# A change to a kernel

A Trainium2 kernel in Tile. Each change is traced through the code before it is run; then its result is given, and at the end why.

## The inputs

The reference program's inputs, by name, type and shape:

~~~text
L0_attn_x: float32 [16, 512, 128]
L0_attn_Wq: float32 [128, 128]
L0_attn_bq: float32 [128]
L0_attn_Wk: float32 [128, 128]
L0_attn_bk: float32 [128]
L0_attn_Wv: float32 [128, 128]
L0_attn_bv: float32 [128]
L0_attn_Wo: float32 [128, 128]
L0_attn_bo: float32 [128]
L0_ffn_gate_w: float32 [8, 128]
L0_ffn_w1: float32 [8, 512, 128]
L0_ffn_w2: float32 [8, 128, 512]
L0_ffn_w3: float32 [8, 512, 128]
~~~

## The kernel

This version passes the check below.

~~~python
import math
from contextlib import ExitStack
import concourse.bass as bass
import concourse.tile as tile
from concourse import mybir
from concourse._compat import with_exitstack
from concourse.masks import make_identity
F32 = mybir.dt.float32
F32R = mybir.dt.float32r
BF16 = mybir.dt.bfloat16
AF = mybir.ActivationFunctionType
ALU = mybir.AluOpType
AX = mybir.AxisListType
P = 128
NHEADS = 16
DK = 8
NG = 4
HR = 32
NPC = 3
HV = 32
GROUPS = (3, 4, 4, 3, 2)
SPG = max(GROUPS)
BIG = 3.0e38
LEAD = 21
LN_EPS = 1e-5
DEN_MIN = 1e-9
JITTER2 = 0.02
@with_exitstack
def post_ln_layer(
    ctx: ExitStack,
    tc: tile.TileContext,
    x: bass.AP,
    wqT: bass.AP,
    bq: bass.AP,
    wkT: bass.AP,
    bk: bass.AP,
    wvT: bass.AP,
    bv: bass.AP,
    woT: bass.AP,
    bo: bass.AP,
    gateT: bass.AP,
    w1T: bass.AP,
    w2T: bass.AP,
    w3T: bass.AP,
    out: bass.AP,
):
    nc = tc.nc
    B, L, D = x.shape
    E, F = w1T.shape[1], w1T.shape[2]
    NT = L // P
    NFC = F // P
    SCALE = 1.0 / math.sqrt(DK)
    assert D == P and L == 512 and NT == 4
    const = ctx.enter_context(tc.tile_pool(name="const", bufs=1))
    work = ctx.enter_context(tc.tile_pool(name="work", bufs=2))
    small = ctx.enter_context(tc.tile_pool(name="small", bufs=2))
    ps = ctx.enter_context(tc.tile_pool(name="ps", bufs=1, space=bass.MemoryType.PSUM))
    group = ctx.enter_context(tc.tile_pool(name="group", bufs=3))
    dram = ctx.enter_context(tc.tile_pool(name="dram", bufs=2, space=bass.MemoryType.DRAM))
    banks = ps.tile([P, 8, 512], F32, name="banks")
    SCORES, MAXIMA, HIDDEN, ELSE, AV = 0, 2, 4, 6, 7
    freed = {k: 0 for k in range(AV)}
    held = []
    shared = [True]
    dealt = [0]
    def age(*ks):
        return min(dealt[0] - freed[k] if k in freed else -1 for k in ks)
    def take(k):
        del freed[k]
        return k
    def release(*ks):
        for k in ks:
            assert k not in freed
            freed[k] = dealt[0]
    def take_pair(home):
        if shared[0] and (home != HIDDEN or AV in freed):
            home = max((SCORES, MAXIMA, HIDDEN), key=lambda k: age(k, k + 1))
        k = home
        return take(k), take(k + 1)
    def pair(ks):
        return banks[:, ks[0] : ks[1] + 1, :]
    def one(dtype=F32):
        def worth(k):
            return age(k, k ^ 1) - 800 if k < ELSE else min(age(k), 800)
        k = max((k for k in sorted(freed) if shared[0] or k >= ELSE), key=worth)
        held.append(take(k))
        bank = banks[:, k, :]
        return bank if dtype == F32 else bank.bitcast(dtype)
    def mm(out, lhsT, rhs, start=True, stop=True):
        nc.tensor.matmul(out, lhsT, rhs, start=start, stop=stop)
        dealt[0] += 2 * rhs.shape[-1]
    class Counted:
        ISSUE = 150
        walked = 0
        def __getattr__(self, name):
            op = getattr(nc.vector, name)
            def counted(*args, **kwargs):
                wide = max(a[:].free_size() for a in args if hasattr(a, "shape"))
                self.walked += wide * (7 if name == "reciprocal" else 1) + self.ISSUE
                return op(*args, **kwargs)
            return counted
    dve = Counted()
    def turned(out, src, identity):
        nc.tensor.transpose(out, src, identity)
        dealt[0] += P
    ident = const.tile([P, P], F32, name="ident")
    make_identity(nc, ident)
    xts = {}
    def load_x(b):
        xt = work.tile([P, NT, D], F32, tag="xt", name=f"xt{b}")
        nc.sync.dma_start(xt, x[b].rearrange("(p t) d -> p t d", t=NT))
        xts[b] = xt
    load_x(0)
    dense = const.tile([P, 4, D], F32, name="dense")
    for i, w in enumerate((wqT, wkT, wvT, woT)):
        nc.sync.dma_start(dense[:, i, :], w)
    gate = const.tile([P, E], F32, name="gate")
    nc.sync.dma_start(gate, gateT)
    bvb = const.tile([P, D], F32, name="bvb")
    nc.sync.dma_start(bvb, bv.partition_broadcast(P))
    bob = const.tile([P, D], F32, name="bob")
    nc.sync.dma_start(bob, bo.partition_broadcast(P))
    bqk = const.tile([P, 2], F32, name="bqk")
    for i, bias in enumerate((bq, bk)):
        nc.sync.dma_start(bqk[:, i : i + 1], bias.rearrange("(d o) -> d o", o=1))
    NOPS = 3
    qts, kts, mts = [], [], []
    for i in range(NOPS):
        qts.append(const.tile([P, 2, L], F32R, name=f"qt{i}"))
        kts.append(const.tile([P, 2, L], F32R, name=f"kt{i}"))
        mts.append(const.tile([P, 2, L], BF16, name=f"mt{i}"))
    ones_b = const.tile([P, P], BF16, name="ones_b")
    nc.gpsimd.memset(ones_b, 1.0)
    ident_b = const.tile([P, P], BF16, name="ident_b")
    dve.tensor_copy(ident_b, ident)
    keymask = const.tile([P, 1], F32, name="keymask")
    dve.memset(keymask, 1.0)
    dve.memset(keymask[0:1, :], 0.0)
    vaugs = []
    for i in range(2):
        va = const.tile([P, NT, NHEADS, HV], F32, name=f"vaug{i}")
        nc.gpsimd.memset(va, 0.0)
        nc.gpsimd.memset(va[:, :, :, 16:18], 2.0)
        dve.tensor_scalar(
            va[:, 0, :, 17:18], va[:, 0, :, 17:18], keymask, None, ALU.mult
        )
        vaugs.append(va)
    revidx = const.tile([P, E], F32, name="revidx")
    for e in range(E):
        dve.memset(revidx[:, e : e + 1], float(E - e))
    mhalf = const.tile([P, NT], F32, name="mhalf")
    dve.memset(mhalf, -0.5)
    WROW = 2 * F + NFC * D
    wcat = dram.tile([E * P, WROW], F32, name="wcat")
    def concat_weights(e, part):
        rows = wcat.rearrange("(e p) c -> p e c", p=P)
        w = (w1T, w3T, w2T.rearrange("p e c d -> p e (c d)"))[part]
        nc.sync.dma_start(rows[:, e, part * F : (part + 1) * F], w[:, e, :])
    def tiles_of(cap):
        return 2 * cap // P + E - 1
    CAP = SPG * L
    JT = CAP // P
    KT = tiles_of(CAP)
    ZW = 260
    before = const.tile([P, P], F32, name="before")
    nc.gpsimd.memset(before, 1.0)
    nc.gpsimd.affine_select(
        before, before, pattern=[[1, P]], compare_op=ALU.is_gt, fill=0.0, base=0,
        channel_multiplier=-1,
    )
    zeros = const.tile([P, ZW], F32, name="zeros")
    nc.gpsimd.memset(zeros, 0.0)
    ones = const.tile([P, P], F32, name="ones")
    nc.gpsimd.memset(ones, 1.0)
    ones8 = const.tile([P, E], F32, name="ones8")
    dve.memset(ones8, 1.0)
    zero8 = const.tile([P, E], F32, name="zero8")
    dve.memset(zero8, 0.0)
    edge = const.tile([P, JT], F32, name="edge")
    for j in range(JT):
        dve.memset(edge[:, j : j + 1], float(j * P))
    kidx = const.tile([P, KT], F32, name="kidx")
    for k in range(KT):
        dve.memset(kidx[:, k : k + 1], float(k))
    pidx_i = const.tile([P, 1], mybir.dt.int32, name="pidx_i")
    nc.gpsimd.iota(pidx_i, pattern=[[0, 1]], base=0, channel_multiplier=1)
    pidx = const.tile([P, 1], F32, name="pidx")
    dve.tensor_copy(pidx, pidx_i)
    def transposed(dst, src_tiles):
        for t, s in enumerate(src_tiles):
            turned(dst[:, t * P : (t + 1) * P], s, ident)
    XW = D + 2
    YROWS = SPG * NT * P * 2
    token = const.tile([P, SPG, NT], F32, name="token")
    dve.tensor_scalar_mul(token[:, 0, 0:1], pidx, float(2 * NT))
    for t in range(1, NT):
        dve.tensor_scalar_add(token[:, 0, t : t + 1], token[:, 0, 0:1], float(2 * t))
    for i in range(1, SPG):
        dve.tensor_scalar_add(token[:, i, :], token[:, 0, :], float(i * P * NT * 2))
    nobody = const.tile([P, KT], F32, name="nobody")
    dve.tensor_scalar(nobody, kidx, float(P), float(YROWS), ALU.mult, ALU.add)
    dve.tensor_scalar_add(nobody, nobody, pidx)
    def layernorm(dst, z, tag):
        st = small.tile([P, NT, 6], F32, tag="lnst", name=f"lnst{tag}")
        mv = small.tile([P, NT, 2], F32, tag="lnmv", name=f"lnmv{tag}")
        for t in range(NT):
            dve.bn_stats(st[:, t, :], z[:, t, :])
            yield MORE
        for t in range(NT):
            dve.bn_aggr(mv[:, t, :], st[:, t, :])
        rs = small.tile([P, NT], F32, tag="lnrs", name=f"lnrs{tag}")
        dve.tensor_scalar_add(rs, mv[:, :, 1], LN_EPS)
        nc.gpsimd.tensor_tensor(rs, rs, mhalf, ALU.pow)
        yield REST
        yield None
        off = small.tile([P, NT], F32, tag="lnoff", name=f"lnoff{tag}")
        dve.scalar_tensor_tensor(off, mv[:, :, 0], -1.0, rs, ALU.mult, ALU.mult)
        for t in range(NT):
            if t > 0:
                yield TURN
            nc.scalar.activation(
                dst[:, t, 0:D], z[:, t, :], AF.Identity, bias=off[:, t : t + 1],
                scale=rs[:, t : t + 1],
            )
    ONE = "one"
    PAIR = "pair"
    TURN = "turn"
    POOL = "pool"
    NOW = "now"
    REST = "rest"
    LONG = "long"
    MORE = "more"
    SCORE = 680
    qkrows, xTs, vas, xbs, nms, oTs = {}, {}, {}, {}, {}, {}
    def project(b):
        xt = xts[b]
        yield ONE
        pt = one()
        transposed(pt, [xt[:, t, :] for t in range(NT)])
        xT = work.tile([P, L], F32, tag="xT", name=f"xT{b}")
        nc.scalar.copy(xT, pt)
        xTs[b] = xT
        qkrows[b] = [
            dram.tile([NHEADS, HR, L], F32, tag=f"{n}row", name=f"{n}row{b}") for n in "qk"
        ]
        for i, rows in enumerate(qkrows[b]):
            yield ONE
            qk = one()
            mm(qk, dense[:, i, :], xT)
            hi = work.tile([P, L], F32R, tag=f"hi{i}", name=f"hi{i}_{b}", bufs=1)
            nc.scalar.activation(hi, qk, AF.Identity, bias=bqk[:, i : i + 1])
            lo = work.tile([P, L], F32R, tag=f"lo{i}", name=f"lo{i}_{b}", bufs=1)
            dve.scalar_tensor_tensor(
                lo, qk, bqk[:, i : i + 1], hi.bitcast(F32), ALU.add, ALU.subtract
            )
            for r, src in enumerate(((hi, lo, lo, hi), (hi, lo, hi, lo))[i]):
                nc.sync.dma_start(rows[:, DK * r : DK * r + DK, :], src.bitcast(F32))
    def values(b):
        yield ONE
        xt, xT = xts.pop(b), xTs.pop(b)
        xb = work.tile([P, NT, D], F32, tag="xb", name=f"xb{b}", bufs=3)
        nc.gpsimd.tensor_tensor(
            xb, xt, bob.unsqueeze(1).to_broadcast([P, NT, D]), ALU.add
        )
        va = vaugs[b % 2]
        for h in range(2):
            if h == 1:
                yield LONG
            pv, ts = one(), slice(2 * h, 2 * h + 2)
            for t in range(2):
                mm(
                    pv[:, t * D : (t + 1) * D], xT[:, (2 * h + t) * P : (2 * h + t + 1) * P],
                    dense[:, 2, :],
                )
            dve.tensor_tensor(
                va[:, ts, :, 0:DK],
                pv[:, 0 : 2 * D].rearrange("p (t h d) -> p t h d", t=2, d=DK),
                bvb.rearrange("p (h d) -> p h d", d=DK).unsqueeze(1).to_broadcast([P, 2, NHEADS, DK]),
                ALU.add,
            )
        nc.gpsimd.tensor_copy(va[:, 1:NT, :, DK : 2 * DK], va[:, 1:NT, :, 0:DK])
        nc.gpsimd.tensor_scalar(
            va[:, 0, :, DK : 2 * DK], va[:, 0, :, 0:DK], keymask, None, ALU.mult
        )
        xbs[b], vas[b] = xb, va
    def operands(b, half):
        return tuple(o[(2 * b + half) % NOPS] for o in (qts, kts, mts))
    def load_operands(b, half):
        for o, rows in zip(operands(b, half), qkrows[b]):
            nc.sync.dma_start(
                o.bitcast(F32),
                rows[8 * half : 8 * half + 8, :, :].rearrange("(s j) r l -> (j r) s l", j=4),
            )
    def maxima(b, n):
        half, s, t, m = n // 16, n // 8 % 2, n // 2 % 4, (n + LEAD + 1) % 2
        qt, kt, _ = operands(b, half)
        if n % 16 == 0:
            nms[b, half] = small.tile([P, NT, 2, 4], F32, tag="nm", name=f"nm{b}_{half}")
        ks = take_pair(MAXIMA)
        pm = pair(ks)
        for u in range(2):
            at = slice(HR * (2 * m + u), HR * (2 * m + u + 1))
            nc.tensor.matmul(
                pm[:, u, :], qt[at, s, t * P : (t + 1) * P], kt[at, s, :], start=True, stop=True
            )
        dealt[0] += SCORE // 2
        return ks, nms[b, half][:, t, s, 2 * m : 2 * m + 2]
    def reduce_maxima(ks, nm):
        dve.tensor_reduce(nm, pair(ks), AX.X, ALU.max, negate=True)
        release(*ks)
    def put_maxima(b, half):
        yield NOW
        nm = nms.pop((b, half)).rearrange("p t s j -> p t j s")
        pc = small.tile([P, NT, 4, NPC, 2], BF16, tag="pc", name=f"pc{b}_{half}")
        for r in range(NPC):
            nc.gpsimd.tensor_copy(pc[:, :, :, r, :], nm)
            if r < NPC - 1:
                rest = small.tile([P, NT, 4, 2], F32, tag="rest", name=f"rest{b}_{half}_{r}")
                nc.gpsimd.tensor_tensor(rest, nm, pc[:, :, :, r, :], ALU.subtract)
                nm = rest
        yield REST
        yield ONE
        n = 8 * NPC
        pm = one(BF16)
        for t in range(NT):
            turned(
                pm[0:n, t * P : (t + 1) * P],
                pc[:, t, :, :, :].rearrange("p j r s -> p (j r s)"), ident_b,
            )
        mT = work.tile([n, L], BF16, tag="mT", name=f"mT{b}_{half}", bufs=1)
        nc.scalar.copy(mT, pm[0:n, 0:L])
        mt = operands(b, half)[2]
        for j in range(4):
            nc.sync.dma_start(
                mt[HR * j : HR * j + NPC, :, :], mT[2 * NPC * j : 2 * NPC * (j + 1), :]
            )
    exs = {}
    def scores(b, n):
        g, c, m = n // 8, n // 2 % 4, n % 2
        qt, kt, mt = operands(b, g // 2)
        ks = take_pair(SCORES)
        pc = pair(ks)
        for first in (True, False):
            for u in range(2):
                at = HR * (2 * m + u)
                if first:
                    nc.tensor.matmul(
                        pc[:, u, :], ones_b[at : at + NPC, :], mt[at : at + NPC, g % 2, :],
                        start=True, stop=False,
                    )
                else:
                    nc.tensor.matmul(
                        pc[:, u, :], kt[at : at + HR, g % 2, c * P : (c + 1) * P],
                        qt[at : at + HR, g % 2, :], start=False, stop=True,
                    )
            if first:
                yield
        dealt[0] += SCORE // 2
        yield ks
    def exponentials(b, n, ks):
        ex = work.tile([P, 2, L], F32, tag="ex", name=f"ex{b}_{n}", bufs=4)
        nc.scalar.activation(ex, pair(ks), AF.Exp, scale=SCALE)
        release(*ks)
        exs[b, n] = ex
    def weighted(b, n):
        g, c = n // 8, n // 2 % 4
        av, ex = banks[:, AV, :], (exs.pop((b, n)), exs.pop((b, n + 1)))
        for j in range(4):
            nc.tensor.matmul(
                av[32 * j : 32 * j + 32, :], vas[b][:, c, 4 * g + j, :], ex[j // 2][:, j % 2, :],
                start=(c == 0), stop=(c == NT - 1),
            )
        dealt[0] += 2 * L
        if c == NT - 1:
            oT = work.tile([P, L], F32, tag="oT", name=f"oT{b}_{g}", bufs=5)
            nc.scalar.copy(oT, av)
            oTs[b, g] = oT
    def after_attention(b, grp):
        at = work.tile([P, NT, D], F32, tag="turned", name=f"at{b}")
        aw = work.tile([P, NT, NHEADS, 18], F32, tag="aw", name=f"aw{b}", bufs=1)
        for t in range(NT):
            yield ONE
            po = one()
            transposed(po, [oTs[b, g][:, t * P : (t + 1) * P] for g in range(NG)])
            nc.scalar.copy(aw[:, t, :, :], po.rearrange("p (h r) -> p h r", r=HV)[:, :, 0:18])
        yield None
        n = NT * NHEADS
        heads = aw.rearrange("p t h r -> p (t h) r")
        dve.scalar_tensor_tensor(
            heads[:, :, 17], heads[:, :, 16], DEN_MIN, heads[:, :, 17], ALU.mult, ALU.max
        )
        den = small.tile([P, n, 2], F32, tag="den", name=f"den{b}")
        for h in range(2):
            yield MORE
            some = slice(h * n // 2, (h + 1) * n // 2)
            dve.reciprocal(den[:, some, :], heads[:, some, 16:18])
        both = work.tile([P, n, 2, DK], F32, tag="wide", name=f"both{b}")
        for t in range(NT):
            some = slice(t * NHEADS, (t + 1) * NHEADS)
            (dve if tail[0] else nc.gpsimd).tensor_tensor(
                both[:, some, :, :],
                heads[:, some, 0:16].rearrange("p h (s d) -> p h s d", d=DK),
                den[:, some, :].unsqueeze(3).to_broadcast([P, NHEADS, 2, DK]),
                ALU.mult,
            )
            nc.gpsimd.tensor_tensor(
                at[:, t, :].rearrange("p (h d) -> p h d", d=DK), both[:, some, 0, :],
                both[:, some, 1, :], ALU.add,
            )
        for _ in range(2 if tail[0] else 4):
            yield REST
        yield ONE
        pa = one()
        transposed(pa, [at[:, t, :] for t in range(NT)])
        aT = work.tile([P, L], F32, tag="turned", name=f"aT{b}")
        nc.scalar.copy(aT, pa)
        z = work.tile([P, NT, D], F32, tag="z", name=f"z{b}", bufs=4)
        xb = xbs.pop(b)
        for h in range(2):
            yield LONG
            pa, ts = one(), slice(2 * h, 2 * h + 2)
            for t in range(2):
                mm(
                    pa[:, t * D : (t + 1) * D], aT[:, (2 * h + t) * P : (2 * h + t + 1) * P],
                    dense[:, 3, :],
                )
            dve.tensor_tensor(
                z[:, ts, :], pa[:, 0 : 2 * D].rearrange("p (t d) -> p t d", d=D), xb[:, ts, :], ALU.add
            )
        yield None
        x1 = work.tile([P, NT, XW], F32, tag="x1", name=f"x1_{b}")
        nc.gpsimd.tensor_copy(x1[:, :, D], token[:, b - grp.first, :])
        yield from layernorm(x1, z, f"a{b}")
        nc.scalar.dma_start(
            grp.x1[b - grp.first].rearrange("p (t d) -> p t d", d=D), x1[:, :, 0:D]
        )
        yield ONE
        px = one()
        transposed(px, [x1[:, t, 0:D] for t in range(NT)])
        x1T = work.tile([P, L], F32, tag="turned", name=f"x1T{b}")
        nc.scalar.copy(x1T, px)
        yield from route(b, x1, x1T, grp)
        if b == grp.first + grp.size - 1:
            yield None
            yield from plan(grp)
            ready.append(grp)
    class Group:
        def __init__(self, g):
            self.g, self.size, self.first = g, GROUPS[g], sum(GROUPS[:g])
            self.cap = self.size * L
            self.tiles = tiles_of(self.cap)
            self.puts = f"puts{g}"
            self.gets = f"gets{g}"
            self.xg = xgs[g % 2][0 : E * self.cap, :]
            self.yd = dram.tile([YROWS + tiles_of(CAP) * P, D], F32, tag="yd", name=f"yd{g}")
            self.x1 = dram.tile([SPG, P, NT * D], F32, tag="x1d", name=f"x1d{g}", bufs=3)
            self.wts = group.tile([P, SPG, 2, NT], F32, tag="wts", name=f"wts{g}")
            self.count = zero8
            self.at = {}
            self.last = False
    xgs = []
    for i in range(2):
        xgs.append(dram.tile([E * CAP, XW], F32, name=f"xg{i}", bufs=1))
    CLEARS = 32
    def clear(i, part):
        rows = E * CAP // CLEARS
        wide = rows * XW // P
        nc.sync.dma_start(
            xgs[i][part * rows : (part + 1) * rows, :]
            .rearrange("(p r) d -> p (r d)", p=P).rearrange("p (n c) -> p n c", c=ZW),
            zeros.unsqueeze(1).to_broadcast([P, wide // ZW, ZW]),
        )
    def route(b, x1, x1T, grp):
        i = b - grp.first
        quick = i == grp.size - 1
        eng = dve if quick else nc.gpsimd
        yield ONE
        pg = one()
        for t in range(NT):
            mm(pg[:, t * E : (t + 1) * E], x1T[:, t * P : (t + 1) * P], gate)
        lg = small.tile([P, 2, NT, E], F32, tag="lg", name=f"lg{b}")
        nc.scalar.copy(lg[:, 0, :, :], pg[:, 0 : NT * E].rearrange("p (t e) -> p t e", e=E))
        mx = small.tile([P, 2, NT], F32, tag="mx", name=f"mx{b}")
        oh = small.tile([P, 2, NT, E], F32, tag="oh", name=f"oh{b}")
        ix = small.tile([P, 2, NT], F32, tag="ix", name=f"ix{b}")
        wide = [P, NT, E]
        for s in range(2):
            yield None
            if s == 1:
                dve.scalar_tensor_tensor(
                    lg[:, 1, :, :], oh[:, 0, :, :], -BIG, lg[:, 0, :, :], ALU.mult, ALU.add
                )
            dve.tensor_reduce(mx[:, s, :], lg[:, s, :, :], AX.X, ALU.max)
            yield MORE
            eq = small.tile(wide, F32, tag="eq", name=f"eq{b}_{s}")
            dve.tensor_tensor(
                eq, lg[:, s, :, :], mx[:, s, :].unsqueeze(2).to_broadcast(wide), ALU.is_equal
            )
            dve.tensor_tensor(eq, eq, revidx.unsqueeze(1).to_broadcast(wide), ALU.mult)
            yield MORE
            dve.tensor_reduce(ix[:, s, :], eq, AX.X, ALU.max)
            dve.tensor_tensor(
                oh[:, s, :, :], eq, ix[:, s, :].unsqueeze(2).to_broadcast(wide), ALU.is_equal
            )
        yield None
        nc.gpsimd.tensor_copy(x1[:, :, D + 1], ix[:, 0, :])
        ab = small.tile(wide, F32, tag="ab", name=f"ab{b}")
        dve.scalar_tensor_tensor(
            ab, lg[:, 0, :, :], -1.0, lg[:, 0, :, :], ALU.mult, ALU.max
        )
        fac = small.tile([P, 2, NT, E], F32, tag="fac", name=f"fac{b}")
        for s in range(2):
            dve.tensor_tensor(
                fac[:, s, :, :], ab, mx[:, s, :].unsqueeze(2).to_broadcast(wide), ALU.max
            )
        yield None
        dif = small.tile([P, 2 * NT, E], F32, tag="dif", name=f"dif{b}")
        dve.tensor_tensor(
            dif,
            mx.rearrange("p s t -> p (s t)").unsqueeze(2).to_broadcast([P, 2 * NT, E]),
            lg.rearrange("p s t e -> p (s t) e"),
            ALU.subtract,
        )
        keep = small.tile([P, 2 * NT, E], F32, tag="keep", name=f"keep{b}")
        dve.scalar_tensor_tensor(
            keep, fac.rearrange("p s t e -> p (s t) e"), JITTER2, dif, ALU.mult, ALU.is_ge
        )
        ez = small.tile([P, 2 * NT, E], F32, tag="ez", name=f"ez{b}")
        nc.scalar.activation(ez, dif, AF.Exp, scale=-1.0)
        yield None
        dve.tensor_tensor(ez, ez, keep, ALU.mult)
        sm = small.tile([P, 2 * NT], F32, tag="sm", name=f"sm{b}")
        dve.tensor_reduce(sm, ez, AX.X, ALU.add)
        dve.reciprocal(sm, sm)
        yield MORE
        dve.scalar_tensor_tensor(
            ez, oh.rearrange("p s t e -> p (s t) e"), 0.5,
            sm.unsqueeze(2).to_broadcast([P, 2 * NT, E]), ALU.mult, ALU.mult,
        )
        dve.tensor_reduce(
            grp.wts[:, i, :, :], ez.rearrange("p (s t) e -> p s t e", s=2), AX.X, ALU.add
        )
        sel = small.tile(wide, F32, tag="sel", name=f"sel{b}")
        eng.tensor_tensor(sel, oh[:, 0, :, :], oh[:, 1, :, :], ALU.add)
        yield ONE
        flat = sel.rearrange("p t e -> p (t e)")
        n = NT * E
        pk = one()
        mm(pk[:, 0:n], before, flat)
        mm(pk[:, n : 2 * n], ones, flat)
        pre = small.tile([P, 2, NT, E], F32, tag="pre", name=f"pre{b}")
        nc.scalar.copy(pre, pk[:, 0 : 2 * n].rearrange("p (s t e) -> p s t e", s=2, e=E))
        yield None
        rank = small.tile([P, NT + 1, E], F32, tag="rank", name=f"rank{b}")
        eng.tensor_copy(rank[:, 0, :], grp.count)
        for t in range(NT):
            if t % 2 == 1 and quick:
                yield MORE
            eng.tensor_tensor(
                rank[:, t + 1, :], rank[:, t, :], pre[:, 1, t, :], ALU.add
            )
        grp.count = rank[:, NT, :]
        full = small.tile(wide, F32, tag="full", name=f"full{b}")
        eng.tensor_tensor(
            full, rank[:, 0:NT, :], pre[:, 0, :, :], ALU.add
        )
        if quick:
            yield None
        own = small.tile([P, 2, NT, E], F32, tag="own", name=f"own{b}")
        for s in range(2):
            eng.tensor_tensor(own[:, s, :, :], oh[:, s, :, :], full, ALU.mult)
        if quick:
            yield MORE
        else:
            yield REST
            yield REST
            yield None
        rk = small.tile([P, 2, NT], F32, tag="rk", name=f"rk{b}")
        dve.tensor_reduce(rk, own, AX.X, ALU.add)
        slot = small.tile([P, 2, NT], F32, tag="slot", name=f"slot{b}")
        dve.tensor_scalar(
            slot, ix, -float(grp.cap), float(E * grp.cap), ALU.mult, ALU.add
        )
        sloti = small.tile([P, 2, NT], mybir.dt.int32, tag="sloti", name=f"sloti{b}")
        dve.tensor_tensor(sloti, slot, rk, ALU.add)
        for t in range(NT):
            for s in range(2):
                yield POOL
                put = nc.gpsimd.indirect_dma_start(
                    out=grp.xg, out_offset=bass.IndirectOffsetOnAxis(ap=sloti[:, s, t : t + 1], axis=0),
                    in_=x1[:, t, :], in_offset=None,
                    bounds_check=E * grp.cap - 1, oob_is_err=True,
                )
                tc.declare_no_dep(put.ins, group=grp.puts, reason="rows of different tokens")
                tc.add_to_no_dep_group(grp.puts, put.ins)
    def plan(grp):
        g, I32 = grp.g, mybir.dt.int32
        JT, KT = grp.cap // P, grp.tiles
        full = small.tile([P, E, JT], F32, tag="pl_full", name=f"pl_full{g}")
        dve.tensor_tensor(
            full, grp.count.unsqueeze(2).to_broadcast([P, E, JT]),
            edge[:, 0:JT].unsqueeze(1).to_broadcast([P, E, JT]), ALU.is_gt,
        )
        num = small.tile([P, E], F32, tag="pl_num", name=f"pl_num{g}")
        dve.tensor_reduce(num, full, AX.X, ALU.add)
        end = small.tile([P, E], F32, tag="pl_end", name=f"pl_end{g}")
        dve.tensor_tensor_scan(end, ones8, num, 0.0, ALU.mult, ALU.add)
        yield None
        past = small.tile([P, KT, E], F32, tag="pl_past", name=f"pl_past{g}")
        wide = [P, KT, E]
        dve.tensor_tensor(
            past, kidx[:, 0:KT].unsqueeze(2).to_broadcast(wide), end.unsqueeze(1).to_broadcast(wide), ALU.is_ge
        )
        ek = small.tile([P, KT], F32, tag="pl_ek", name=f"pl_ek{g}")
        dve.tensor_reduce(ek, past, AX.X, ALU.add)
        step = small.tile([P, E], F32, tag="pl_step", name=f"pl_step{g}")
        dve.tensor_scalar_mul(step, grp.count, -1.0)
        dve.tensor_tensor(step[:, 0 : E - 1], step[:, 0 : E - 1], grp.count[:, 1:E], ALU.add)
        steps = small.tile([P, KT, E], F32, tag="pl_steps", name=f"pl_steps{g}", bufs=1)
        dve.tensor_tensor(steps, past, step.unsqueeze(1).to_broadcast(wide), ALU.mult)
        own = small.tile([P, KT], F32, tag="pl_own", name=f"pl_own{g}")
        dve.tensor_reduce(own, steps, AX.X, ALU.add)
        yield None
        dve.tensor_tensor(past, past, num.unsqueeze(1).to_broadcast(wide), ALU.mult)
        jk = small.tile([P, KT], F32, tag="pl_jk", name=f"pl_jk{g}")
        dve.tensor_reduce(jk, past, AX.X, ALU.add)
        dve.tensor_tensor(jk, kidx[:, 0:KT], jk, ALU.subtract)
        dve.tensor_scalar_min(ek, ek, float(E - 1))
        dve.tensor_scalar_min(jk, jk, float(JT - 1))
        yield None
        grp.rows = group.tile([P, 2 * KT], I32, tag="rows", name=f"rows{g}")
        rows = grp.rows.rearrange("p (k s) -> p k s", s=2)
        dve.tensor_scalar_mul(rows[:, :, 0], ek, float(P))
        dve.tensor_scalar_mul(jk, jk, float(P))
        dve.scalar_tensor_tensor(rows[:, :, 1], ek, float(grp.cap), jk, ALU.mult, ALU.add)
        dve.tensor_scalar_add(jk, jk, pidx)
        grp.mark = group.tile([P, 3, KT], F32, tag="mark", name=f"mark{g}")
        dve.tensor_scalar(grp.mark[:, 0, :], ek, -1.0, float(E), ALU.mult, ALU.add)
        dve.scalar_tensor_tensor(
            grp.mark[:, 1, :], own, grp.count[:, 0:1], jk, ALU.add, ALU.is_gt
        )
        dve.tensor_tensor(grp.mark[:, 2, :], grp.mark[:, 1, :], nobody[:, 0:KT], ALU.mult)
        dve.tensor_tensor(grp.mark[:, 2, :], nobody[:, 0:KT], grp.mark[:, 2, :], ALU.subtract)
    FETCHES = 4
    def rows_of(grp, k):
        if k % FETCHES == 0:
            why = "plan() clamps both"
            n = min(2 * FETCHES, 2 * (grp.tiles - k))
            _, at = nc.values_load_multi_w_load_instructions(
                grp.rows[0:1, 2 * k : 2 * k + n], engines=[mybir.EngineType.SP], min_val=0,
                max_val=E * CAP, skip_runtime_bounds_check_because=why,
            )
            grp.at[k // FETCHES] = [
                nc.s_assert_within(
                    r, 0, (E * grp.cap - P) if i % 2 else (E - 1) * P,
                    skip_runtime_bounds_check_because=why,
                )
                for i, r in enumerate(at)
            ]
        return grp.at[k // FETCHES][k % FETCHES * 2 : k % FETCHES * 2 + 2]
    def fetch_tokens(grp, k):
        xs = work.tile([P, XW], F32, tag="xs", name=f"xs{grp.g}_{k}", bufs=7)
        nc.sync.dma_start(xs, grp.xg[bass.ds(rows_of(grp, k)[1], P), :])
        return xs
    def fetch_weights(grp, k):
        ws = work.tile([P, WROW], F32, tag="ws", name=f"ws{grp.g}_{k}", bufs=7)
        at = grp.at[k // FETCHES][k % FETCHES * 2]
        nc.sync.dma_start(ws, wcat[bass.ds(at, P), :])
        return ws
    def experts(grp):
        g, KT = grp.g, grp.tiles
        wss, xss, xsTs, hTs, tos, puts = {}, {}, {}, {}, {}, []
        def up(k, s, ks):
            for c in range(NFC):
                if c == NFC // 2:
                    yield None
                f = s * F + c * P
                mm(banks[:, ks[s], c * P : (c + 1) * P], wss[k][:, f : f + P], xsTs[k])
        def activate(k, ks):
            th = work.tile([P, 512], F32, tag="th", name=f"th{g}_{k}", bufs=2)
            nc.scalar.activation(th, banks[:, ks[0], :], AF.Tanh, scale=0.5)
            hT = work.tile([P, 512], F32, tag="hT", name=f"hT{g}_{k}", bufs=3)
            def before():
                dve.scalar_tensor_tensor(th, th, 1.0, banks[:, ks[0], :], ALU.add, ALU.mult)
                release(ks[0])
            def beside():
                dve.tensor_tensor(hT, th, banks[:, ks[1], :], ALU.mult)
                release(ks[1])
                hTs[k] = hT
            late.append(before)
            return beside
        def down_and_turn(j, k):
            pt = one()
            yx = work.tile([P, 2, D], F32, tag="yx", name=f"yx{g}_{k}", bufs=4)
            lo, hi = 0 if j >= 0 else 1, 2 if k < KT else 1
            if k < KT:
                xs = xss.pop(k)
                turned(pt[:, D : 2 * D], xs[:, 0:D], ident)
                xsTs[k] = yx[:, 1, :]
                to = small.tile([P, 1], F32, tag="to", name=f"to{g}_{k}", bufs=6)
                mark = grp.mark[:, :, k : k + 1]
                nc.gpsimd.tensor_scalar(
                    to, xs[:, D + 1 : D + 2], mark[:, 0, :], xs[:, D : D + 1],
                    ALU.is_equal, ALU.add,
                )
                tos[k] = small.tile([P, 1], mybir.dt.int32, tag="toi", name=f"toi{g}_{k}", bufs=8)
                nc.gpsimd.tensor_scalar(
                    tos[k], to, mark[:, 1, :], mark[:, 2, :], ALU.mult, ALU.add
                )
            if j >= 0:
                while j not in hTs:
                    late.pop(0)()
                ws, hT = wss.pop(j), hTs.pop(j)
                for c in range(NFC):
                    mm(
                        pt[:, 0:D], hT[:, c * P : (c + 1) * P],
                        ws[:, 2 * F + c * D : 2 * F + (c + 1) * D],
                        start=(c == 0), stop=(c == NFC - 1),
                    )
            nc.scalar.copy(
                yx[:, lo:hi, :], pt[:, lo * D : hi * D].rearrange("p (s d) -> p s d", d=D)
            )
            if j >= 0:
                puts.append((yx, tos.pop(j)))
        def put_results():
            yx, to = puts.pop(0)
            put = nc.gpsimd.indirect_dma_start(
                out=grp.yd, out_offset=bass.IndirectOffsetOnAxis(ap=to, axis=0),
                in_=yx[:, 0, :], in_offset=None,
                bounds_check=YROWS + tiles_of(CAP) * P - 1, oob_is_err=True,
            )
            tc.declare_no_dep(put.ins, group=grp.gets, reason="rows of different slots")
            tc.add_to_no_dep_group(grp.gets, put.ins)
        for _ in range(0 if tail[0] else DELAY):
            yield TURN
        for k in range(TOKENS):
            xss[k] = fetch_tokens(grp, k)
            if k < AHEAD:
                wss[k] = fetch_weights(grp, k)
            if not tail[0]:
                yield TURN
        for k in range(2):
            yield ONE
            down_and_turn(-1, k)
        for k in range(KT + 2):
            grp.last = k >= KT - 2
            if k < KT:
                yield PAIR
                ks = take_pair(HIDDEN)
                yield from up(k, 0, ks)
                beside = activate(k, ks)
            if k > 1 or k + 2 < KT:
                yield ONE
                while puts:
                    put_results()
                down_and_turn(k - 2, k + 2)
            if k < KT:
                yield None
                yield from up(k, 1, ks)
                late.append(beside)
                if k + TOKENS < KT:
                    xss[k + TOKENS] = fetch_tokens(grp, k + TOKENS)
                if k + AHEAD < KT:
                    wss[k + AHEAD] = fetch_weights(grp, k + AHEAD)
        put_results()
    def finish(grp, i):
        b = grp.first + i
        n = P * NT * 2
        for _ in range(spare[0]):
            yield REST
        yt = work.tile([P, NT, 2, D], F32, tag="wide", name=f"yt{b}")
        nc.sync.dma_start(
            yt, grp.yd[i * n : (i + 1) * n, :].rearrange("(p t s) d -> p t s d", t=NT, s=2)
        )
        z = work.tile([P, NT, D], F32, tag="z", name=f"z2_{b}", bufs=4)
        nc.sync.dma_start(z.rearrange("p t d -> p (t d)"), grp.x1[i])
        for _ in range(spare[0]):
            yield REST
        yield None
        for t in range(NT):
            if not tail[0]:
                for s in range(2):
                    w = grp.wts[:, i, 1 - s, t : t + 1]
                    nc.gpsimd.tensor_scalar(yt[:, t, s, :], yt[:, t, s, :], w, None, ALU.mult)
                for s in range(2):
                    nc.gpsimd.tensor_tensor(z[:, t, :], yt[:, t, s, :], z[:, t, :], ALU.add)
                yield REST
                continue
            w = grp.wts[:, i, :, t : t + 1]
            dve.scalar_tensor_tensor(
                z[:, t, :], yt[:, t, 1, :], w[:, 0, :], z[:, t, :], ALU.mult, ALU.add
            )
            dve.scalar_tensor_tensor(
                z[:, t, :], yt[:, t, 0, :], w[:, 1, :], z[:, t, :], ALU.mult, ALU.add
            )
            yield MORE
        if not tail[0]:
            yield REST
            yield None
        yield from layernorm(z, z, f"f{b}")
        nc.scalar.dma_start(out[b].rearrange("(p t) d -> p t d", t=NT), z)
    ready, finishing, late = [], [], []
    tail = [False]
    spare = [3]
    UNITS = 32
    ROOM = 350
    PATIENCE = 3
    DELAY = 2
    AHEAD = 3
    TOKENS = 5
    PAUSE = 2400
    CHAIN = 58
    BASE = 1450
    TILE = 12 * 2 * P + P
    grps, active, begun, finals, running = {}, [], {}, [], []
    class Steps:
        def __init__(self, gen, urgent=False):
            self.gen, self.urgent, self.last = gen, urgent, None
            self.more()
        def of(self, grp):
            self.grp, self.left = grp, grp.tiles * TILE
            after = grp.first + grp.size + (GROUPS[grp.g + 1] if grp.g + 1 < len(GROUPS) else 0)
            self.until = UNITS * after + CHAIN + 5
            return self
        def more(self):
            self.need, self.rested = next(self.gen, "end"), dealt[0] + PAUSE
            while held:
                release(held.pop())
            return self.need != "end"
    def start(turn, gen):
        begun.setdefault(turn, []).append(gen)
    def call(f, *args):
        yield REST
        f(*args)
    for b in range(B):
        at = UNITS * b
        if b > 0:
            start(at - UNITS + 2, call(load_operands, b, 0))
            start(at - UNITS + 17, call(load_operands, b, 1))
            start(at - UNITS + 3, values(b))
        if b > 1:
            start(at - 2 * UNITS + 8, call(load_x, b))
            start(at - 2 * UNITS + 22, project(b))
    start(-LEAD + 1, call(load_x, 1))
    start(-LEAD + 4, project(1))
    start(-LEAD + 8, values(0))
    for part in range(CLEARS):
        start(-8 + part, call(clear, 0, part))
        start(2 * UNITS + 24 + part, call(clear, 1, part))
    for e in range(E):
        for part in range(3):
            start(UNITS + 4 + 6 * e + 2 * part, call(concat_weights, e, part))
    def everything():
        for gen in (project(0),):
            gen = Steps(gen)
            while gen.more():
                pass
        for half in range(2):
            load_operands(0, half)
        turn, last_final, carry, served = -LEAD, -UNITS, 0, dve.walked
        before_turn = dealt[0]
        end = UNITS * B
        while turn < end + 2 or active or running or finishing or ready or late:
            b, n = divmod(turn, UNITS)
            now, ahead = 0 <= turn < end, turn + LEAD < end
            if turn == end + 2:
                release(AV)
            turn_takes = max(2000, (dealt[0] - before_turn) * 4 // 5 + 500)
            served = min(served + turn_takes, dve.walked)
            before_turn = dealt[0]
            tail[0] = turn >= end
            shared[0] = turn >= end + 2 or all(gen.need == TURN for gen in running)
            if now:
                unit = scores(b, n)
                next(unit)
            if ahead:
                pm = maxima(*divmod(turn + LEAD, UNITS))
            if now:
                exponentials(b, n, next(unit))
            if n % 2 == 1 and 1 < turn <= end + 1:
                weighted(*divmod(turn - 3, UNITS))
            if ahead:
                reduce_maxima(*pm)
                if (turn + LEAD) % 16 == 15:
                    gen = put_maxima((turn + LEAD) // UNITS, (turn + LEAD) % UNITS // 16)
                    active.insert(0, Steps(gen))
            while late:
                late.pop(0)()
            active.extend(Steps(gen) for gen in begun.pop(turn, []))
            if n == 2 and 0 < b <= B:
                g = next(g for g in range(len(GROUPS)) if b <= sum(GROUPS[: g + 1]))
                if g not in grps:
                    grps[g] = Group(g)
                active.append(Steps(after_attention(b - 1, grps[g]), urgent=b == sum(GROUPS[: g + 1])))
            if finishing and (turn - last_final >= UNITS - 10 or turn >= end):
                if sum(gen in active for gen in finals) < (2 if turn >= end else 1):
                    finals.append(Steps(finishing.pop(0)))
                    active.append(finals[-1])
                    last_final = turn
            if ready and all(gen.grp.last for gen in running) and len(running) < 2:
                grp = ready.pop(0)
                running.append(Steps(experts(grp)).of(grp))
            busy = now and n % 2 == 1
            gen = next((
                gen for gen in active if gen.need == ONE
                or gen.need == LONG and (not busy or gen.last is None or turn - gen.last > 1)
            ), None)
            order = [gen] if gen else []
            order += [gen for gen in active if gen.need not in (ONE, LONG)]
            put = False
            for gen in order:
                if gen.need == POOL and put:
                    continue
                if gen.need == REST and turn >= end and running and dealt[0] < gen.rested:
                    continue
                if gen.last is None:
                    gen.last = turn
                for _ in range(3):
                    free = dve.walked - served < turn_takes - ROOM or turn >= end
                    late_by = turn - gen.last - (1 if gen.urgent else PATIENCE)
                    if not (gen.need in (ONE, LONG, NOW, POOL, REST, TURN) or free or late_by > 0):
                        break
                    put = put or gen.need == POOL
                    gen.last = turn
                    gen.more()
                    if gen.need != MORE:
                        break
                if gen.need == "end":
                    active.remove(gen)
            for gen in list(active):
                if tail[0] and gen.urgent and gen.need in (POOL, TURN, None) and not gen.more():
                    active.remove(gen)
            for gen in running:
                if gen.need == TURN:
                    gen.more()
            if running:
                gen = running[0]
                goal = gen.left / max(gen.until - turn, 1)
                if turn >= end:
                    goal = TILE // 2
                    spare[0] = 1 if gen.grp.g < len(GROUPS) - 1 or finishing else 0
                elif turn < end:
                    goal += BASE
                carry += goal
            else:
                carry = 0
            while running and dealt[0] - before_turn < carry:
                gen, at = running[0], dealt[0]
                if gen.need == TURN:
                    break
                if gen.need == PAIR and (not shared[0] or len(freed) < 6):
                    while late:
                        late.pop(0)()
                if not gen.more():
                    running.pop(0)
                    finishing.extend(finish(gen.grp, i) for i in range(gen.grp.size))
                gen.left -= dealt[0] - at
            carry = max(-600, min(600, carry - dealt[0] + before_turn))
            turn += 1
    with tc.manual_schedule(
        engines={
            mybir.EngineType.PE, mybir.EngineType.DVE, mybir.EngineType.Activation,
            mybir.EngineType.Pool, mybir.EngineType.SP,
        }
    ):
        everything()
def kernel(**inputs):
    import numpy as np
    import concourse.bacc as bacc
    from concourse.bass_utils import run_bass_kernel_spmd
    def lay(a, *perm):
        a = np.asarray(a)
        return np.ascontiguousarray(a.transpose(perm) if perm else a)
    g = {k: np.asarray(v) for k, v in inputs.items()}
    E, F, D = g["L0_ffn_w1"].shape
    laid = {
        "x": lay(g["L0_attn_x"]),
        "wqT": lay(g["L0_attn_Wq"], 1, 0), "bq": lay(g["L0_attn_bq"]),
        "wkT": lay(g["L0_attn_Wk"], 1, 0), "bk": lay(g["L0_attn_bk"]),
        "wvT": lay(g["L0_attn_Wv"], 1, 0), "bv": lay(g["L0_attn_bv"]),
        "woT": lay(g["L0_attn_Wo"], 1, 0), "bo": lay(g["L0_attn_bo"]),
        "gateT": lay(g["L0_ffn_gate_w"], 1, 0),
        "w1T": lay(g["L0_ffn_w1"], 2, 0, 1),
        "w2T": lay(g["L0_ffn_w2"].reshape(E, D, F // P, P), 3, 0, 2, 1),
        "w3T": lay(g["L0_ffn_w3"], 2, 0, 1),
    }
    nc = bacc.Bacc("TRN2", target_bir_lowering=False, num_devices=1)
    arrays, args = {}, []
    for name, a in laid.items():
        arrays[f"in_{name}"] = a
        args.append(
            nc.dram_tensor(f"in_{name}", a.shape, mybir.dt.from_np(a.dtype), kind="ExternalInput").ap()
        )
    args.append(nc.dram_tensor("out_0", laid["x"].shape, F32, kind="ExternalOutput").ap())
    with tile.TileContext(nc) as tc:
        post_ln_layer(tc, *args)
    r = run_bass_kernel_spmd(nc, [arrays], core_ids=[0])
    return r.results[0]["out_0"]
~~~

## The check

Each version is built for the chip and then run in the instruction-level simulator with its race detector on. The run must end, and the outputs must be finite and agree with the reference within bounds. A version can fail by a data race, a semaphore race, a deadlock, NaN or inf, wrong values, a read of memory that it has not written, or a refusal by the build. The simulator fills memory that was never written with NaN and refuses most reads of bytes that still belong to an earlier tile. Tile gives a tile its slot at its first write; tiles of one tag take their slots in the order in which the code first writes them, while other ready work may be reordered; a deadlock over slots is found when the kernel is built. The race detector takes semaphore waits and drains, with what follows from them, as order. Queue order serves between TensorE's matmuls and transposes, except in the row-tile case below; on another engine it does not order a compute instruction's write after an earlier compute instruction's read, whatever the distance. It also counts as data races, when nothing orders them, two engines on one PSUM bank and 32-partition quadrant, reads included; two matmuls from different row tiles of one tiling mode into one bank and quadrant; and two Pool instructions in which different Q7 cores both read or both write the same 16 partitions, the cores being counted from each operand's start partition. A wait on an engine's compute instruction covers its earlier compute instructions. Most reads of SBUF or PSUM bytes last written under another tensor's name are refused, padding included.

## Change 1, to the kernel above

~~~diff
--- before.py
+++ after.py
@@ -313,12 +313,13 @@
         nm = nms.pop((b, half)).rearrange("p t s j -> p t j s")
         pc = small.tile([P, NT, 4, NPC, 2], BF16, tag="pc", name=f"pc{b}_{half}")
         for r in range(NPC):
-            nc.gpsimd.tensor_copy(pc[:, :, :, r, :], nm)
+            dve.tensor_copy(pc[:, :, :, r, :], nm)
+            if r == 1:
+                yield NOW
             if r < NPC - 1:
                 rest = small.tile([P, NT, 4, 2], F32, tag="rest", name=f"rest{b}_{half}_{r}")
-                nc.gpsimd.tensor_tensor(rest, nm, pc[:, :, :, r, :], ALU.subtract)
+                dve.tensor_tensor(rest, nm, pc[:, :, :, r, :], ALU.subtract)
                 nm = rest
-        yield REST
         yield ONE
         n = 8 * NPC
         pm = one(BF16)
@@ -541,7 +542,7 @@
             grp.wts[:, i, :, :], ez.rearrange("p (s t) e -> p s t e", s=2), AX.X, ALU.add
         )
         sel = small.tile(wide, F32, tag="sel", name=f"sel{b}")
-        eng.tensor_tensor(sel, oh[:, 0, :, :], oh[:, 1, :, :], ALU.add)
+        dve.tensor_tensor(sel, oh[:, 0, :, :], oh[:, 1, :, :], ALU.add)
         yield ONE
         flat = sel.rearrange("p t e -> p (t e)")
         n = NT * E
@@ -810,6 +811,7 @@
     TOKENS = 5
     PAUSE = 2400
     CHAIN = 58
+    FILL = 12
     BASE = 1450
     TILE = 12 * 2 * P + P
     grps, active, begun, finals, running = {}, [], {}, [], []
@@ -820,7 +822,7 @@
         def of(self, grp):
             self.grp, self.left = grp, grp.tiles * TILE
             after = grp.first + grp.size + (GROUPS[grp.g + 1] if grp.g + 1 < len(GROUPS) else 0)
-            self.until = UNITS * after + CHAIN + 5
+            self.until = UNITS * after + CHAIN + FILL
             return self
         def more(self):
             self.need, self.rested = next(self.gen, "end"), dealt[0] + PAUSE
@@ -858,7 +860,7 @@
         for half in range(2):
             load_operands(0, half)
         turn, last_final, carry, served = -LEAD, -UNITS, 0, dve.walked
-        before_turn = dealt[0]
+        before_turn, owed = dealt[0], False
         end = UNITS * B
         while turn < end + 2 or active or running or finishing or ready or late:
             b, n = divmod(turn, UNITS)
@@ -905,6 +907,9 @@
                 gen for gen in active if gen.need == ONE
                 or gen.need == LONG and (not busy or gen.last is None or turn - gen.last > 1)
             ), None)
+            if owed:
+                gen = None
+            taken = gen is not None and now
             order = [gen] if gen else []
             order += [gen for gen in active if gen.need not in (ONE, LONG)]
             put = False
@@ -948,6 +953,9 @@
                 gen, at = running[0], dealt[0]
                 if gen.need == TURN:
                     break
+                owed = gen.need == ONE and taken
+                if owed:
+                    break
                 if gen.need == PAIR and (not shared[0] or len(freed) < 6):
                     while late:
                         late.pop(0)()
@@ -955,7 +963,7 @@
                     running.pop(0)
                     finishing.extend(finish(gen.grp, i) for i in range(gen.grp.size))
                 gen.left -= dealt[0] - at
-            carry = max(-600, min(600, carry - dealt[0] + before_turn))
+            carry = max(-600, min(1200, carry - dealt[0] + before_turn))
             turn += 1
     with tc.manual_schedule(
         engines={
~~~

### Trace

1. Hunks in order.
- `put_maxima`: three copies into `pc` and two subtractions into `rest` move from Pool to VectorE; a `yield NOW` comes after the second copy; `yield REST` goes.
- `route`: `sel` is always written by VectorE.
- `FILL = 12`: `until` grows by 7 turns.
- `owed`/`taken`: an active generator's ONE turn can be withheld, and a running expert's ONE can be deferred. This touches bank 6 and trace order.
- carry cap: 600 becomes 1200.

2. Operands of the moved VectorE ops. `dve.tensor_copy(pc[:, :, :, r, :], nm)` reads fp32 SBUF and writes bf16 SBUF. The partition dim is whole and three free dims follow. `nm` is the `p t j s` view or the `rest` tile, both shaped [P, 4, 4, 2]. The counter evaluates `a[:].free_size()` on tiles and APs that have a shape, as `reduce_maxima` already feeds it APs. Both inputs of the subtraction start at partition 0, so the two-quadrant hang of the Trainium skill's VectorE page does not arise. These operands are legal.

3. Does anything read `rest` or `pc` before its write? r=0: copy, then rest_0 = nm - pc0. r=1: copy of rest_0, then a yield, then rest_1 = rest_0 - pc1. r=2: copy of rest_1. The yield separates pc1's write from its read, and `nm` is a local that keeps rest_0. `rest` has two slots and two tiles per call. The next call comes 16 turns later. Same-engine read-after-write needs a semaphore, and Tile generates it. PE transposes `pc` after the last copy.

4. Does `mt` still get written before `scores` reads it? `put_maxima` is created at the turn with (turn+21)%16 == 15, for instance turn -6; its first scores come at turn 0. Construction stops at the first NOW; the same turn's loop resumes it to the second NOW. Turn -5: NOW goes to ONE. Turn -4: ONE is first in `active`, so the transposes and DMAs follow. Before the change, REST at -5 gave ONE at -4 too. With an `owed` turn, which needs `now` and so cannot come before turn 0, a later call's ONE slips by a turn, or two at worst (step 5). It stays ahead of that call's first scores.

5. Can `owed` stick, starving active ONEs or looping for ever? It is set only inside `while running and dealt[0] - before_turn < carry`, when `running[0].need == ONE` and `taken`. On the next turn `if owed: gen = None` makes `taken` false, so the first entry of the while loop clears it. Entry needs carry above what the turn has dealt. On breaking, carry is positive; the next goal is at least about 1450 plus left/remaining. An odd turn deals 340+340+1024 = 1704, and an even one 680. Near the end of a group an odd turn may be missed, but the following even turn enters. At `turn >= end`, `taken` is false. `running[0]` stays at ONE meanwhile, so the TURN break cannot hide the clear. It terminates.

6. Is project(b) delayed past `load_operands(b, 0)`? It starts at at-42 and must finish three ONEs by at-30; otherwise DRAM rows are read before writing. In those 12 turns the competitors are up to two LONGs and two or so ONEs of `after_attention`, plus one `put_maxima` ONE at n=28. That is about eight requests. An expert tile deals 3200, and experts receive roughly 1000 to 1300 per turn, so their ONE arises about every third turn and withholds at most that many turns. About eight openings remain, and project also gets the gaps while `after_attention` is at None, MORE, REST or TURN (layernorm alone spans several turns). It is close on paper, yet project need not wait for every competitor: px and the gate product come after the layernorm gap. `values(b)` starts at at-29 and has a whole unit of slack.

7. Banks with the larger carry. In unshared mode `one()` has only bank 6, and `more()` releases `held` after every step. A second PAIR in one turn first drains `late`, which holds `before` and `beside`, so banks 4 and 5 are back in `freed`. Deferring a ONE keeps only 4 and 5 taken, and scores use 0/1 and maxima 2/3. When AV is not free, HIDDEN stays home even in shared mode. No assertion or KeyError follows, and engine access to a reused bank is ordered by Tile.

8. Later group ends: does `xgs[g % 2]` get overwritten before it is fetched? Group 0: `until` = 32*7+70 = 294. Group 2's first batch is 7, whose `after_attention` starts at 258; its puts lie at the end of a chain near 55 turns, so about 313. Group 1: 422 against 386 plus about 55 = 441. Token fetches run five tiles ahead of the end. The trace order holds.

9. Slots with three buffers: `wts4` is first written by batch 14, whose chain starts at 482, at about 510. It needs wts1's last reader earlier. Group 1 ends near 422; finals start at 422, 444, 466 and 488. Each reads `wts` about seven to eleven turns in, so by about 499. The margin shrinks by seven but stays positive.

10. `yd`: group 2's first scatter follows group 1's end near 422. Group 0's finals at about 294, 316 and 338 have read theirs.

11. The tail: group 2's `until` goes from 511 to 518, past `end` = 512. Does tag `wide` (two slots) jam? Two finals may be active there, each holding a `yt`. Batch 15's `both` is written after four ONEs from 514, at about 518 or 519, and is read within the same step. The yt tiles appear only after a REST gated by PAUSE, about 519 to 521. Starting the finals later moves them away from `both(15)`. The exact turns depend on the dealt counts and cannot be fixed by hand; a cycle would need both yts written and unread at 518. Nothing found forces it.

12. `sel` on VectorE: `oh` is written by VectorE and the reader is PE via `mm(pk...)`. Inputs are same-quadrant SBUF tensors. Slot reuse waits on PE through Tile.

13. Weighing: no access is left unordered and no operand is illegal. The remaining risks are trace-order ones, chiefly project's third ONE against `load_operands`, then slot cycles in the tail (D). The riskiest new access is the `mt` read under delayed ONEs, closed by `active.insert(0, Steps(gen))` with six turns of lead. The forecast is a pass.

Verdict before the run: it passes the check (chance of passing: 77 in 100).

### Result

The version deadlocked.

~~~text
DeadlockException: Deadlock detected!
Tile both15_14206 (needed by I-14207, InstTensorTensor from kernel.py::100) is waiting for a slot of tag 'wide' of pool 'work' (bufs=2); all of that tag's slots are held by yt7_14152, yt8_14169.
Tile th3_4_14337 (needed by I-14338, InstActivation from kernel.py::682) is waiting for a slot of tag 'th' of pool 'work' (bufs=2); all of that tag's slots are held by th3_2_14200, th3_3_14256.
Tile xs3_11_14482 (needed by I-14483, InstDMACopy from kernel.py::664) is waiting for a slot of tag 'xs' of pool 'work' (bufs=7); all of that tag's slots are held by xs3_10_14439, xs3_4_14024, xs3_5_14130, xs3_6_14184, xs3_7_14248, xs3_8_14312, xs3_9_14376.
If the tiles on a line above must be live at the same time, raise bufs= for their tag or give some of them another tag.
  line 1003, in kernel: with tile.TileContext(nc) as tc:
~~~

## Trying a fix

Step 11 of the trace raised this cycle and dismissed it. Tag `wide` has two slots; `yt7` and `yt8`, group 2's first finals, hold both when `both15` asks for one. Their VectorE readers are traced after `both15`'s writer on the same queue, so neither slot can be freed; the `th3_4` and `xs3_11` lines likely follow from that blocked queue. `FILL` set it off: group 2's `until` is 32*14+58+12 = 518 instead of 511, past `end` = 512, where two finals may run, while `after_attention(15)` reaches `both15` near 518. This repair keeps two finals off both slots. Tag `ex` has slots of the same 4 KiB, idle after its last readers at turn 513, so it costs no space. Group 2 also has to end before the tail, lest three layernorms meet on the two-slot `lnrs`.

~~~diff
--- before.py
+++ after.py
@@ -770,5 +770,8 @@
         for _ in range(spare[0]):
             yield REST
-        yt = work.tile([P, NT, 2, D], F32, tag="wide", name=f"yt{b}")
+        yt = work.tile(
+            [P, NT, 2, D], F32, tag="ex" if tail[0] else "wide", name=f"yt{b}",
+            bufs=4 if tail[0] else 2,
+        )
         nc.sync.dma_start(
             yt, grp.yd[i * n : (i + 1) * n, :].rearrange("(p t s) d -> p t s d", t=NT, s=2)
@@ -824,4 +827,6 @@
             after = grp.first + grp.size + (GROUPS[grp.g + 1] if grp.g + 1 < len(GROUPS) else 0)
             self.until = UNITS * after + CHAIN + FILL
+            if after < B:
+                self.until = min(self.until, UNITS * B - 1)
             return self
         def more(self):
~~~

In the tail `both15` competes with at most one earlier `yt` for `wide`. At turn 512 only two `ex` tiles still await readers, leaving two of four slots for the two finals; later all four serve them. Group 2's goal returns to turn 511, while groups 0 and 1 keep `FILL`. No space is added. The remaining risk is a slot cycle on `lnrs` or `lnoff` if the `owed` turns shift the finals into batch 15's layernorm; a pass is likelier. Chance of passing: 77 in 100.

The patched version passed the check.

The run confirms that the two hunks together clear the deadlock in the check; the patched version was not run on a chip. It cures the fault: `yt` leaves `wide` in the tail, so group 2's finals cannot fill it. "Group 2 also has to end before the tail" and "`FILL` set it off" are not shown, since no run tested either hunk alone. The cap gives up `FILL` for group 2. The limit `(2 if turn >= end else 1)` is another place to mend.

## Why change 1 failed

The deciding rule is the slot count together with the traced order: under `manual_schedule` an engine keeps the order of the code, so a first write that waits for reads queued behind it on the same engine never starts. In the tail both sides are on VectorE. Before the change, group 2's target of 511 lay just below `end`, where the limit on finals rises. The target is the likely trigger; the `owed` break and the cap of 1200 also move turns.

On a chip. The build stops while the instructions are being ordered, so no program exists and nothing reaches a chip.

The trace in hindsight. Step 11 failed. It named the right tag, tile and condition ("both yts written and unread at 518"), then placed the `yt` tiles at "about 519 to 521" and held that later finals move away from `both(15)`. Neither was derived.

While group 3 runs in the tail, `spare[0]` is 1. A REST costs `PAUSE = 2400` dealt columns against a goal of `TILE // 2` = 1600 a turn, so about two turns. `after_attention(15)` starts at 514. Four ONEs take it to about 517, and the MORE steps bring `both` at about 518. Finals begun near 513 and 514 would have both `yt` tiles written and not fully read there; the exact turns are not printed. 518 is a pacing target, not a fixed end for group 2, so it rules out no such start.

Moving a group's target from 511 to 518, across the turn at which the limit on finals changes from 1 to 2, was a concrete warning. Step 13 then ranked this risk below the `project` delay and forecast a pass.

To carry over. When a change moves the traced order of tiles that share a tag, as a pacing constant does that moves a group's end across a turn at which a concurrency limit rises, count the tiles of that tag written but not yet fully read at every later first write of it. If the tag is full there and its pending reads stand behind that write, on the same in-order engine or through other waits, the build ends in a deadlock.
